# A change to a kernel

A Trainium2 kernel in raw Bass. Each change is traced through the code before it is run; then its result is given, and at the end why.

## The inputs

The reference program's inputs, by name, type and shape:

~~~text
L0_attn_x: float32 [2, 4096, 256]
L0_attn_weight_qkv: float32 [256, 768]
L0_attn_out_w: float32 [256, 256]
L0_attn_out_b: float32 [256]
L0_ffn_w1: float32 [1024, 256]
L0_ffn_b1: float32 [1024]
L0_ffn_w2: float32 [256, 1024]
L0_ffn_b2: float32 [256]
L1_attn_ln_gamma: float32 [256]
L1_attn_ln_beta: float32 [256]
L1_attn_W_up: float32 [256, 256]
L1_attn_b_up: float32 [256]
L1_attn_conv_w: float32 [128, 1, 3]
L1_attn_conv_b: float32 [128]
L1_attn_W_delta: float32 [128, 128]
L1_attn_b_delta: float32 [128]
L1_attn_W_B: float32 [128, 64]
L1_attn_W_C: float32 [128, 64]
L1_attn_A_log: float32 [128, 64]
L1_attn_D: float32 [128]
L1_attn_W_down: float32 [128, 256]
L1_attn_b_down: float32 [256]
L1_ffn_gate_w: float32 [16, 256]
L1_ffn_Wg: float32 [16, 512, 256]
L1_ffn_Wu: float32 [16, 512, 256]
L1_ffn_Wd: float32 [16, 256, 512]
L1_ffn_Ws_g: float32 [512, 256]
L1_ffn_Ws_u: float32 [512, 256]
L1_ffn_Ws_d: float32 [256, 512]
~~~

## The kernel

This version passes the check below. Parts that the changes do not touch are left out, as marked.

~~~python
from contextlib import ExitStack
import concourse.bass as bass
from concourse import mybir
F32 = mybir.dt.float32
F32R = mybir.dt.float32r
F16 = mybir.dt.float16
I32 = mybir.dt.int32
U32 = mybir.dt.uint32
ALU = mybir.AluOpType
ACT = mybir.ActivationFunctionType
AX_X = mybir.AxisListType.X
P = 128
BATCH = 2
SEQ = 4096
TOKENS = BATCH * SEQ
D = 256
DC = D // P
GROUP = 512
GT = GROUP // P
GROUPS = SEQ // GROUP
# ... lines 21 to 25 left out
        self.engine, self.passed, self.base = engine, {}, {}
# ... lines 27 to 32 left out
class Stage:
    def __init__(self, nc, ctx, sems, name):
        self.nc, self.ctx, self.sems, self.name = nc, ctx, sems, name
    def sb(self, name, shape, dtype=F32):
        return self.ctx.enter_context(self.nc.sbuf_tensor(f"{name}_sb", shape, dtype))
    def ring(self, name, n, shape, dtype=F32):
        return [self.sb(f"{name}{i}", shape, dtype) for i in range(n)]
    def ps(self, name, shape):
        return self.ctx.enter_context(self.nc.psum_tensor(name, shape, F32))
    def sem(self, name):
        return self.sems.enter_context(self.nc.semaphore(f"{self.name}_{name}"))
    def sem_ring(self, name, n):
        return [self.sem(f"{name}{i}") for i in range(n)]
# ... lines 46 to 76 left out
class Constants(Stage):
    def __init__(self, nc, ctx, sems):
        super().__init__(nc, ctx, sems, "consts")
# ... lines 80 to 91 left out
class Fence:
    def __init__(self, nc, sems):
        self.sem = sems.enter_context(nc.semaphore("stage_end"))
# ... lines 95 to 102 left out
class LayerNorm(Stage):
    def __init__(self, nc, ctx, sems, name):
        super().__init__(nc, ctx, sems, name)
# ... lines 106 to 136 left out
class KeysValues(Stage):
    def __init__(self, nc, ctx, sems):
        super().__init__(nc, ctx, sems, "kv")
# ... lines 140 to 159 left out
class Layer0Weights(Stage):
    def __init__(self, nc, ctx, sems, a):
        super().__init__(nc, ctx, sems, "w0")
# ... lines 163 to 182 left out
    def raw_room(self, room, ffn):
        self.raw_w1T = room.sb("w1T_raw", [P, DC, self.hidden])
        self.raw_w2T = room.sb("w2T_raw", [P, self.hb, D])
        self.raw_qkv = room.sb("qkv_raw", [P, 3 * DC, D])
        self.raw_wo = room.sb("wo_raw", [P, DC, D])
        self.low = room.sb("low_band", [P, 3 * DC, P], F16)
# ... lines 189 to 282 left out
class Ffn0(Stage):
    def __init__(self, nc, ctx, sems):
        super().__init__(nc, ctx, sems, "ffn")
# ... lines 286 to 288 left out
        self.xt_hi = self.ring("xt_hi_b", 2, [P, GROUP], F32R)
        self.xt_lo = self.ring("xt_lo_b", 2, [P, GROUP], F32R)
        self.xt_16 = self.ring("xt_16_b", 2, [P, GROUP], F16)
        self.x_16 = self.sb("x_16_b", [P, GT, P], F16)
        self.g_out = self.ring("g_out_b", G_BUFFERS, [P, GT, D])
        self.h_hi = self.ring("h_hi_b", SLOTS, [P, GROUP], F32R)
        self.h_lo = self.ring("h_lo_b", SLOTS, [P, GROUP], F32R)
        self.ln = LayerNorm(nc, ctx, sems, "ln0")
        self.s_x = self.sem_ring("x_landed", X_BUFFERS)
# ... lines 298 to 313 left out
def ffn0_order(b, hidden, out, load, after, begin):
    first = b * GROUPS
    for n in range(-GROUP_LEAD, ALL_HID + GATES_AT + 1):
# ... lines 317 to 320 left out
        for g in range(GROUPS):
            if 0 <= n - 8 * g + GROUP_LEAD < GROUP_LEAD:
                load(first + g, n - 8 * g + GROUP_LEAD)
# ... lines 324 to 327 left out
def ffn0_sync(e, w, k, wt, a, b, g_dram):
    x_dram = a["x"]
    def load(G, s):
        if s == 0:
            w.wait_ge(k.s_turned, 2 * (G - X_BUFFERS + 1))
            w.wait_ge(k.s_kv, KEEPS * (G - X_BUFFERS + 1))
            e.dma_start(k.x[G % X_BUFFERS][:, :, :], x_dram[G * GROUP:(G + 1) * GROUP, :].rearrange("(j p) d -> p j d", p=P)).then_inc(k.s_x[G % X_BUFFERS], 16)
    def save(G):
        w.wait_ge(k.s_gate, G + 1)
        e.dma_start(g_dram[G * GROUP:(G + 1) * GROUP, :].rearrange("(j p) d -> p j d", p=P),
# ... lines 338 to 342 left out
    ffn0_order(b, nothing, nothing, load, after, lambda n: weights0_sync(e, w, wt, a, n))
def ffn0_landings(k, b):
    n = (b + 1) * GROUPS
    return [(sem, 16 * len(range(i, n, X_BUFFERS))) for i, sem in enumerate(k.s_x)] + [
        (sem, 16 * n // G_BUFFERS) for sem in k.s_g_saved]
def ffn0_vector(e, w, k, wt, kv, b):
    def statistics(G, half):
        x = k.x[G % X_BUFFERS]
        w.wait_ge(k.s_x[G % X_BUFFERS], 16 * (G // X_BUFFERS + 1))
# ... lines 352 to 362 left out
    def load(G, s):
        first, half = part(LN_STATS_AT, s), part(LN_APPLY_AT, s)
        if first is not None:
            statistics(G, first)
        if half is not None:
            apply(G, half)
        if s == TURN0_AT + 2:
            w.wait_ge(k.s_xt_16, G + 1)
            w.wait_ge(k.s_xt_hi, 2 * G + 1)
            w.wait_ge(k.s_hid, 8 * (G - 1))
            e.tensor_tensor(k.xt_lo[G % 2][:, :], k.turn_bank[:, :], f32(k.xt_hi[G % 2][:, :]), ALU.subtract).then_inc(k.s_xt_lo, 1)
        if s == TURN1_AT + 2:
            cols = slice(G % GROUPS * GROUP, (G % GROUPS + 1) * GROUP)
            w.wait_ge(k.s_xt_hi, 2 * G + 2)
            e.tensor_tensor(kv.k_lo[:, cols], k.turn_bank[:, :], f32(kv.k_hi[:, cols]), ALU.subtract).then_inc(k.s_xt_lo, 1)
# ... lines 378 to 396 left out
    ffn0_order(b, hidden, nothing, load, after, lambda n: weights0_vector(e, w, wt, k, n))
def ffn0_gpsimd(e, w, k, wt, kv, consts, b):
# ... lines 399 to 410 left out
    def load(G, s):
        if s == LN_RSTD_AT:
            norm_rstd_gpsimd(e, w, k.ln, consts, GT, G)
        if s == KEEP_AT:
            keep(G)
        if s == TURN0_AT + 2:
            cols = slice(G % GROUPS * GROUP, (G % GROUPS + 1) * GROUP)
            w.wait_ge(k.s_xt_16, G + 1)
            e.tensor_scalar(kv.k16[:, cols], k.xt_16[G % 2][:, :], 1.0, 0.0, ALU.mult, ALU.add).then_inc(k.s_kv, 1)
# ... lines 420 to 425 left out
    ffn0_order(b, nothing, nothing, load, after, nothing)
def ffn0_tensor(e, w, k, wt, kv, consts, b):
    def load(G, s):
        if s not in (TURN0_AT, TURN1_AT):
            return
        c, x = (TURN0_AT, TURN1_AT).index(s), k.x[G % X_BUFFERS]
        w.wait_ge(k.ln.s_normed, GT * (G + 1))
        w.wait_ge(k.s_xt_lo, 2 * G + c)
        w.wait_ge(consts.ready, CONSTS_READY)
        for j in range(GT):
            turned = e.transpose(k.turn_bank[:, j * P:(j + 1) * P], x[:, j, c * P:(c + 1) * P], consts.identity[:, :])
        turned.then_inc(k.s_turned, 1)
    def hidden(H):
        G, f = divmod(H, 8)
        g = G % GROUPS
        cols = slice(g * GROUP, (g + 1) * GROUP)
# ... lines 442 to 466 left out
    ffn0_order(b, hidden, out, load, nothing, lambda n: weights0_tensor(e, w, wt, consts, k, n))
def ffn0_scalar(e, w, k, wt, kv, b):
    def load(G, s):
        if s == TURN0_AT + 1:
            w.wait_ge(k.s_turned, 2 * G + 1)
            w.wait_ge(k.s_kv, KEEPS * (G - 1))
            e.activation(k.xt_16[G % 2][:, :], k.turn_bank[:, :], ACT.Copy).then_inc(k.s_xt_16, 1)
            w.wait_ge(k.s_hid, 8 * (G - 1))
            e.activation(k.xt_hi[G % 2][:, :], k.turn_bank[:, :], ACT.Copy).then_inc(k.s_xt_hi, 1)
        if s == TURN1_AT + 1:
            g = G % GROUPS
            w.wait_ge(k.s_turned, 2 * G + 2)
            e.activation(kv.k_hi[:, g * GROUP:(g + 1) * GROUP], k.turn_bank[:, :], ACT.Copy).then_inc(k.s_xt_hi, 1)
# ... lines 480 to 501 left out
    ffn0_order(b, hidden, nothing, load, after, lambda n: weights0_scalar(e, w, wt, n))
# ... lines 503 to 505 left out
TILES = SEQ // P
STEPS = TILES * KEY_CHUNKS
class Attention(Stage):
    def __init__(self, nc, ctx, sems):
        super().__init__(nc, ctx, sems, "attn")
# ... lines 511 to 514 left out
        self.q_hi = self.ring("q_hi_b", 2, [P, DC, GROUP], F32R)
        self.q_lo = self.ring("q_lo_b", 2, [P, DC, GROUP], F32R)
# ... lines 517 to 526 left out
        self.ln = LayerNorm(nc, ctx, sems, "ln1")
# ... lines 528 to 530 left out
        self.s_scored = self.sem("scored")
        self.s_chunk_max = self.sem("chunk_max")
        self.s_max = self.sem("max")
        self.s_exp = self.sem("exp")
        self.s_corr = self.sem("corr")
        self.s_turned = self.sem("turned")
        self.s_pt_hi = self.sem("pt_hi")
        self.s_pt_lo = self.sem("pt_lo")
        self.s_pv = self.sem("pv")
        self.s_scaled = self.sem("acc_scaled")
        self.s_acc = self.sem("acc")
        self.s_sum = self.sem("sum")
        self.s_recip = self.sem("recip")
        self.s_y = self.sem("y")
        self.s_y_turned = self.sem("y_turned")
        self.s_yt_hi = self.sem("yt_hi")
        self.s_yt_lo = self.sem("yt_lo")
        self.s_out = self.sem("out")
        self.s_biased = self.sem("biased")
        self.s_gated = self.sem("gated")
        self.s_x1 = self.sem("x1")
        self.s_x = self.sem_ring("x_moved", 2)
        self.s_g = self.sem_ring("g_landed", 2)
        self.s_xn = self.sem("xn_saved")
        self.w_raw = self.ring("split_raw", 2, [P, 1024])
        self.w_hi = self.ring("split_hi", 2, [P, 1024], F32R)
        self.w_lo = self.ring("split_lo", 2, [P, 1024], F32R)
        self.s_w_raw = self.sem_ring("split_raw_landed", 2)
        self.s_split = self.sem("split")
        self.s_w_saved = self.sem_ring("split_saved", 2)
        self.outputs, self.q_asked = 0, 0
EXPERTS = 16
WEIGHTS = 3 * (EXPERTS + 1)
def raw_weight(a, r):
    expert, kind = divmod(r, 3)
    name = ("WgT", "WuT", "WdT")[kind]
    ap = a[name][expert] if expert < EXPERTS else a[("Ws_gT", "Ws_uT", "Ws_dT")[kind]]
    return ap.rearrange("(c p) n -> p c n", p=P)
def attention_order(b, scores, running_max, exponentials, turn, values, accumulate, queries, residual):
    first, last = b * STEPS, (b + 1) * STEPS - 1
    for band in range(DC):
        queries(b * GROUPS, band)
    scores(first, 0)
    scores(first, 1)
    running_max(first)
    exponentials(first)
    pending = None
    for i in range(first, last + 1):
        t, c = divmod(i, KEY_CHUNKS)
        if t % TILES + GT < TILES:
            if c == KEY_CHUNKS - 1 and t % GT == GT - 2:
                queries(t // GT + 1, 0)
            elif c == 0 and t % GT == GT - 1:
                queries(t // GT + 1, 1)
        if i < last:
            scores(i + 1, 0)
        turn(i, 0)
        if i < last:
            scores(i + 1, 1)
        turn(i, 1)
        if i < last:
            running_max(i + 1)
            exponentials(i + 1)
        values(i, 0)
        if pending is not None:
            next(pending, None)
        values(i, 1)
        accumulate(i)
        if c == KEY_CHUNKS - 1:
            if pending is not None:
                finish(pending)
            pending = residual(t)
# ... lines 603 to 609 stand in the diff
        view = raw_weight(a, r)
        e.dma_start(k.w_raw[r % 2][:, :].rearrange("p (c n) -> p c n", c=view.shape[1]), view).then_inc(k.s_w_raw[r % 2], 16)
    def split_save(r):
        w.wait_ge(k.s_split, 4 * (r + 1))
        e.dma_start(w_dram[0][r], f32(k.w_hi[r % 2][:, :])).then_inc(k.s_w_saved[r % 2], 16)
        e.dma_start(w_dram[1][r], f32(k.w_lo[r % 2][:, :])).then_inc(k.s_w_saved[r % 2], 16)
    def residual(t):
        if t % TILES and t <= WEIGHTS:
            split_save(t - 1)
        if t < WEIGHTS:
            split_load(t)
        rows = slice(t * P, (t + 1) * P)
        x, s_x, n = k.x[t % 2], k.s_x[t % 2], t // 2
        w.wait_ge(s_x, 32 * n)
        w.wait_ge(k.ln.s_normed, t - 1)
        e.dma_start(x[:, :], x_dram[rows, :]).then_inc(s_x, 16)
        w.wait_ge(k.s_gated, t - 1)
        e.dma_start(k.g[t % 2][:, :], g_dram[rows, :]).then_inc(k.s_g[t % 2], 16)
        yield
        yield
        w.wait_ge(k.s_x1, t + 1)
        e.dma_start(x1_dram[rows, :], x[:, :]).then_inc(s_x, 16)
# ... lines 632 to 637 stand in the diff
def attention_landings(k, b):
    n = (b + 1) * TILES
    saved = min(n, WEIGHTS)
    return [(k.s_x[0], 16 * n), (k.s_x[1], 16 * n), (k.s_g[0], 16 * n // 2),
            (k.s_g[1], 16 * n // 2), (k.s_xn, 16 * n)] + [
        (sem, 32 * len(range(i, saved, 2))) for i, sem in enumerate(k.s_w_saved)]
def attention_vector(e, w, k, wt, b):
    def queries(G, band):
        w.wait_ge(k.s_q_hi, DC * G + band + 1)
        w.wait_ge(k.s_scored, 8 * GT * (G - 1))
        e.tensor_tensor(k.q_lo[G % 2][:, band, :], k.misc[:, :], f32(k.q_hi[G % 2][:, band, :]), ALU.subtract).then_inc(k.s_q_lo, 1)
    def running_max(i):
        t, c = divmod(i, KEY_CHUNKS)
        v = k.cols[t % 2]
        w.wait_ge(k.s_scored, 2 * (i + 1))
        if c == 0:
            w.wait_ge(k.s_y, t - 1)
        e.tensor_reduce(v[:, 0, c:c + 1], k.scores[i % 2][:, :], AX_X, ALU.max, negate=True).then_inc(k.s_chunk_max, 1)
        w.wait_ge(k.s_chunk_max, i + 1)
        if c == 0:
            e.tensor_copy(v[:, 1, 0:1], v[:, 0, 0:1]).then_inc(k.s_max, 1)
        else:
            w.wait_ge(k.s_max, i)
            e.tensor_tensor(v[:, 1, c:c + 1], v[:, 1, c - 1:c], v[:, 0, c:c + 1], ALU.min).then_inc(k.s_max, 1)
    def turn(i, half):
        n = 2 * i + half
        w.wait_ge(k.s_pt_hi, n + 1)
        w.wait_ge(k.s_pv, n - 1)
        e.tensor_tensor(k.pt_lo[n % 2][:, :], k.pt[n % 2][:, :], f32(k.pt_hi[n % 2][:, :]), ALU.subtract).then_inc(k.s_pt_lo, 1)
    def accumulate(i):
        t, c = divmod(i, KEY_CHUNKS)
        v, acc = k.cols[t % 2], k.acc[t % 2]
        w.wait_ge(k.s_pv, 2 * (i + 1))
        if c == 0:
            w.wait_ge(k.s_x1, t - 1)
            e.tensor_copy(acc[:, :], k.y_bank[:, 0:D]).then_inc(k.s_scaled, 1)
            w.wait_ge(k.s_exp, i + 1)
            e.tensor_copy(v[:, 4, 0:1], v[:, 3, 0:1]).then_inc(k.s_sum, 1)
        else:
            w.wait_ge(k.s_corr, (KEY_CHUNKS - 1) * t + c)
            w.wait_ge(k.s_acc, i)
            e.scalar_tensor_tensor(acc[:, :], acc[:, :], v[:, 2, c:c + 1], k.y_bank[:, 0:D], ALU.mult, ALU.add).then_inc(k.s_scaled, 1)
            w.wait_ge(k.s_exp, i + 1)
            w.wait_ge(k.s_sum, i)
            e.scalar_tensor_tensor(v[:, 4, c:c + 1], v[:, 4, c - 1:c], v[:, 2, c:c + 1], v[:, 3, c:c + 1],
                                   ALU.mult, ALU.add).then_inc(k.s_sum, 1)
        w.wait_ge(k.s_scaled, i + 1)
        e.tensor_tensor(acc[:, P:D], acc[:, P:D], k.y_bank[:, D:D + P], ALU.add).then_inc(k.s_acc, 1)
    def residual(t):
        v, acc, x = k.cols[t % 2], k.acc[t % 2], k.x[t % 2]
        w.wait_ge(k.s_sum, KEY_CHUNKS * (t + 1))
        e.reciprocal(v[:, 0, KEY_CHUNKS:KEY_CHUNKS + 1], v[:, 4, KEY_CHUNKS - 1:KEY_CHUNKS]).then_inc(k.s_recip, 1)
        w.wait_ge(k.s_recip, t + 1)
        w.wait_ge(k.s_acc, KEY_CHUNKS * (t + 1))
        e.tensor_scalar(acc[:, :], acc[:, :], v[:, 0, KEY_CHUNKS:KEY_CHUNKS + 1], None, ALU.mult).then_inc(k.s_y, 1)
        yield
        w.wait_ge(k.s_yt_hi, t + 1)
        w.wait_ge(k.s_out, t)
        e.tensor_tensor(k.yt_lo[:, :, :], k.misc[:, 0:D].rearrange("p (c q) -> p c q", c=DC), f32(k.yt_hi[:, :, :]),
                        ALU.subtract).then_inc(k.s_yt_lo, 1)
        yield
        w.wait_ge(k.s_out, t + 1)
        e.tensor_tensor(acc[:, :], k.misc[:, D:2 * D], wt.out_b[:, :], ALU.add).then_inc(k.s_biased, 1)
        yield
        w.wait_ge(k.s_x1, t + 1)
        norm_statistics_vector(e, w, k.ln, [x[:, :]], t)
        w.wait_ge(k.s_xn, 16 * t)
        norm_apply_vector(e, w, k.ln, [x[:, :]], [k.xn[:, :]], t)
    attention_order(b, nothing, running_max, nothing, turn, nothing, accumulate, queries, residual)
def attention_gpsimd(e, w, k, consts, b):
    def split(r, half):
        raw, hi, lo = (t[r % 2][:, half * BANK:(half + 1) * BANK] for t in (k.w_raw, k.w_hi, k.w_lo))
# ... lines 710 to 714 left out
    def residual(t):
# ... lines 716 to 724 left out
        w.wait_ge(k.s_x[t % 2], 32 * n + 16)
# ... lines 726 to 729 left out
def attention_tensor(e, w, k, wt, kv, consts, b):
# ... lines 731 to 744 left out
    def queries(G, band):
        tokens = slice((G % GROUPS) * GROUP, (G % GROUPS + 1) * GROUP)
# ... lines 747 to 826 left out
ALL_CHUNKS = BATCH * CHUNKS
# ... lines 828 to 835 left out
class ScanWeights(Stage):
    def __init__(self, nc, ctx, sems):
        super().__init__(nc, ctx, sems, "w1")
# ... lines 839 to 923 left out
class Fills(Stage):
    def __init__(self, nc, ctx, sems, n):
        super().__init__(nc, ctx, sems, "fills")
# ... lines 927 to 975 left out
class Scan(Stage):
    def __init__(self, nc, ctx, sems, y_bank, decay_banks, c_bank):
        super().__init__(nc, ctx, sems, "scan")
# ... lines 979 to 1000 left out
        self.ln = LayerNorm(nc, ctx, sems, "ln_scan")
# ... lines 1002 to 1087 left out
def scan_sync(e, w, k, fills, wt, a, xn_dram, s_dram, b_dram):
    def prepare(c):
        for s in range(PREPARE_STEPS):
            if s == 0:
                if c > 0:
                    fills.wait_filled(w, "turned", c - 1, DC - 1)
                e.dma_start(k.xn[:, :, :], xn_dram[c * CHUNK:(c + 1) * CHUNK, :].rearrange("(j p) d -> p j d", p=P)).then_inc(k.s_xn, 16)
# ... lines 1095 to 1103 left out
    def load_residual(c):
        for pair in range(GT // 2):
            w.wait_ge(k.s_out[pair], 32 * c)
            e.dma_start(k.out[pair][:, :, :], rows(xn_dram, c, pair)).then_inc(k.s_out[pair], 16)
# ... lines 1108 to 1461 left out
                c_upper(c)
            yield from no_steps(after_part(c, s))
    def decay(S):
        c, n = divmod(S, STATES)
        w.wait_ge(k.s_delta, c + 1)
        w.wait_ge(k.s_scan, S - DECAY_BANKS + 1)
        e.activation(k.decay_banks[S % DECAY_BANKS][:, :], k.delta[c % 2][:, :], ACT.Exp, scale=wt.a[:, n:n + 1]).then_inc(k.s_decay, 1)
    def keep(i):
        m = i % PAIRS
        w.wait_ge(k.s_scan, PAIR * (i + 1))
        e.activation(k.state[:, m * PAIR:(m + 1) * PAIR], k.h[i % H_BUFFERS][:, :, CHUNK - 1], ACT.Copy).then_inc(k.s_kept, 1)
    def gated_upper(c):
        w.wait_ge(k.s_gated, c + 1)
        fills.wait_filled(w, "bc", min(c + 1, ALL_CHUNKS - 1), 1)
        if c > 0:
            fills.wait_filled(w, "down", c - 1, 1)
        e.activation(k.u_hi[:, :], X, ACT.Copy).then_inc(k.s_g_hi, 1)
    def y_out(c):
        w.wait_ge(k.s_y, STATES * (c + 1))
        w.wait_ge(k.s_delta, min(c + 2, ALL_CHUNKS))
        w.wait_ge(k.s_g_lo, c)
        e.activation(X, k.y_bank[:, :], ACT.Copy).then_inc(k.s_y_out, 1)
    def down(c):
        for s in range(DOWN_STEPS):
            if s == 0:
                y_out(c)
            if s == GATED_AT + 1:
                gated_upper(c)
            yield
    yield from scan_order(prepare, nothing, nothing, nothing, nothing, nothing, decay, nothing, nothing, keep, down)
CAPACITY = 2 * SEQ // EXPERTS
LISTS = BATCH * EXPERTS
SLOT_TILES = CAPACITY // P
HIDDEN = 512
HB = HIDDEN // P
ROWS16, COLS32 = 16, 32
SCORE_BITS = 30
BITS_RATE = 1.0
LISTS_RATE = 1.3
SHARED_RATE = 1.0
MOE_RATE = 1.0
ALL_GROUPS = TOKENS // GROUP
BLOCKS_OF = (DC, DC, HB)
BLOCKS = ALL_GROUPS + LISTS
PICK_BITS = 3
PICK_TIES = PICK_BITS + 2 * SCORE_BITS
PICK_RANKS = PICK_TIES + 3
PICK_SLOTS = PICK_RANKS + 9
PICK_LISTS = PICK_SLOTS + 5
QUARTERS = 4
QUARTER = SEQ // QUARTERS
TURNS = QUARTER // P
SIGN_SUM = 2 * CAPACITY - 1 - SEQ
NEXT_FLOAT = 1.25 * 2.0 ** -24
TIES_STEP = 1 + SCORE_BITS
BACK_STEP = TIES_STEP + 4
LISTS_STEP = BACK_STEP + 1
TURN_AT = (7, 8)
LOGITS_AT = 13
GATE_AT = (17, 18, 19, 20)
UP_AT = (29, 31, 33, 35)
DOWN_AT = (40, 41, 43, 44)
FETCH_AT = (0, 4, 19)
BLOCK_STEPS = 19
BLOCK_LENGTH = 48
def pipeline(blocks, step):
    for t in range(BLOCK_STEPS * (len(blocks) - 1) + BLOCK_LENGTH):
        for n, q in enumerate(blocks):
            if 0 <= t - BLOCK_STEPS * n < BLOCK_LENGTH:
                step(q, t - BLOCK_STEPS * n)
        yield
# ... lines 1533 to 1542 stand in the diff
        self.weight = self.sb("moe_weight", [P, LISTS * SLOT_TILES])
        with ExitStack() as blocks:
            room = Stage(nc, blocks, sems, "blocks")
            self.xt_hi = room.ring("moe_xt_hi", 2, [P, DC, CAPACITY], F32R)
            self.xt_lo = room.ring("moe_xt_lo", 2, [P, DC, CAPACITY], F32R)
            self.h_hi = room.sb("moe_h_hi", [P, HB, CAPACITY], F32R)
            self.h_lo = room.sb("moe_h_lo", [P, HB, CAPACITY], F32R)
            with ExitStack() as tmp:
                room = Stage(nc, tmp, sems, "chosen")
                self.scores = room.sb("moe_scores", [P, LISTS, SEQ // P])
                with ExitStack() as inner:
                    self.shared_room(Stage(nc, inner, sems, "shared"))
                with ExitStack() as inner:
                    self.choose_room(Stage(nc, inner, sems, "choose"))
            with ExitStack() as tmp:
# ... lines 1558 to 1563 stand in the diff
        self.s_scatter = self.sem_ring("scattered", 2)
        self.s_ws = self.sem_ring("shared_w_landed", 3)
        self.s_w = self.sem_ring("w_landed", 4)
        self.s_gate_raw = self.sem("gate_raw_landed")
        self.s_gate_w = self.sem("gate_w")
        self.s_xt_hi = self.sem("xt_hi")
        self.s_gate_max = self.sem("gate_max")
        self.s_gate_recip = self.sem("gate_recip")
        self.s_scores = self.sem("scores")
        self.s_gelu = self.sem("gelu")
        self.s_h_hi = self.sem("h_hi")
        self.s_h_lo = self.sem("h_lo")
        self.s_made = self.sem("made")
        self.s_pick = self.sem("pick")
        self.s_signs = self.sem("signs")
# ... lines 1579 to 1584 stand in the diff
        self.gate_lo = room.sb("gate_lo", [P, DC, EXPERTS], F32R)
        self.logits = room.ring("logits", 2, [P, GT, EXPERTS])
        self.small = room.ring("softmax_small", 2, [P, 2, GT])
        self.ws_hi = room.ring("shared_hi", 3, [P, 1024], F32R)
        self.ws_lo = room.ring("shared_lo", 3, [P, 1024], F32R)
    def choose_room(self, room):
        full = [P, LISTS, TILES]
        self.group, self.below = room.sb("group", [P, P]), room.sb("below", [P, P])
        self.lists = room.sb("lists", full)
        self.bits, self.trial, self.step = (room.sb(name, [P, 1], I32) for name in ("bits", "trial", "step"))
        self.count, self.need, self.tie, self.value = (room.sb(name, [P, 1]) for name in ("count", "need", "tie", "value"))
        self.room, self.offset = room.sb("room", [P, 1]), room.sb("offset", [P, 1])
        self.above, self.equal, self.rank, self.tmp = (room.sb(name, full) for name in ("above", "equal", "rank", "tmp"))
        self.row_i, self.iota_i = room.sb("row_i", [P, BATCH * TILES], I32), room.sb("iota_i", [P, COLS32], I32)
        self.row_f, self.iota_f = room.sb("row_f", [P, BATCH * TILES]), room.sb("iota_f", [P, COLS32])
        self.left = room.ring("onehot_left", 2, [P, TILES, 2 * ROWS16])
    def right(self, l):
        return self.x[l % 2][:, :, :].rearrange("p a b -> p (a b)").rearrange("p (t c) -> p t c", c=COLS32)
    def ws(self, kind):
        return [t[kind][:, :].rearrange("p (c n) -> p c n", c=BLOCKS_OF[kind]) for t in (self.ws_hi, self.ws_lo)]
    def expert_w(self, r):
        return [t[r % 4][:, :].rearrange("p (c n) -> p c n", c=BLOCKS_OF[r % 3]) for t in (self.w_hi, self.w_lo)]
def moe_order(pace, prepare, shared, choose, experts, last):
    yield from prepare
    yield from pipeline(range(ALL_GROUPS), shared)
    pace.rate = BITS_RATE
    for step, _ in enumerate(choose):
        if step == BACK_STEP:
            pace.rate = LISTS_RATE
        yield
    pace.rate = MOE_RATE
    yield from pipeline(range(ALL_GROUPS, BLOCKS), experts)
    yield from last
def prepare_steps():
    yield from no_steps(3)
CHOOSE_STEPS = LISTS_STEP + 2 * (LISTS + 1) + 1
def flat(t):
# ... lines 1622 to 1627 stand in the diff
            fills.wait_filled(w, "moe_turned", q - 2, DC - 1)
# ... lines 1629 to 1635 stand in the diff
            yield
    def keep(q, pair):
        fills.wait_emptied(w, "moe_down", q, 2 * pair)
        fills.wait_emptied(w, "moe_down", q, 2 * pair + 1)
        rows = acc_dram[q * GROUP + pair * 2 * P:q * GROUP + (pair + 1) * 2 * P, :]
        e.dma_start(rows.rearrange("(j p) d -> p j d", p=P), k.out[pair][:, :, :]).then_inc(k.s_saved[pair], 16)
    def shared(q, s):
        if s == 0 and q > 0:
            load(q)
        pair = part((DOWN_AT[1] + 2, DOWN_AT[3] + 2), s)
        if pair is not None:
            keep(q, pair)
    def choose():
        yield from no_steps(CHOOSE_STEPS - 1)
        wait_lists(w, fills)
        for kind in range(2):
            e.dma_start(list_dram[kind].rearrange("l (a c) -> a l c", a=ROWS16),
                        k.lists[kind * ROWS16:(kind + 1) * ROWS16, :, :]).then_inc(k.s_lists, 16)
        w.wait_ge(k.s_lists, 32)
        slots = lambda kind: list_dram[kind].rearrange("l (p j) -> p l j", p=P)
        as_lists = lambda ap: ap.rearrange("p (l j) -> p l j", j=SLOT_TILES)
        e.dma_start(as_lists(k.tmp[:, 0:SLOT_TILES, :].rearrange("p a b -> p (a b)")), slots(0)).then_inc(k.s_back, 16)
        e.dma_start(as_lists(k.weight[:, :]), slots(1)).then_inc(k.s_back, 16)
        yield
    def fetch(r):
        if r == 0:
            w.wait_ge(k.s_pick, PICK_LISTS + 2 * LISTS + 1)
            wait_lists(w, fills)
            w.wait_ge(k.s_hot, 2 * LISTS)
        wait_expert_slot(w, fills, r)
        for half, slot in enumerate((k.w_hi[r % 4], k.w_lo[r % 4])):
            e.dma_start(f32(slot[:, :]), w_dram[half][r]).then_inc(k.s_w[r % 4], 16)
    def routed(q, s):
        expert, b = divmod(q - ALL_GROUPS, BATCH)
        kind = part(FETCH_AT, s)
        if b == 0 and kind is not None:
            fetch(3 * expert + kind)
    yield from moe_order(pace, prepare(), shared, choose(), routed, last)
def moe_landings(k):
    each = 16 * ALL_GROUPS
    return [(k.s_x[0], each // 2), (k.s_x[1], each // 2), (k.s_saved[0], each), (k.s_saved[1], each),
            (k.s_gather[0], 64 * LISTS // 2), (k.s_gather[1], 64 * LISTS // 2), (k.s_scatter[0], 32 * LISTS),
            (k.s_scatter[1], 32 * LISTS), (k.s_gate_raw, 16), (k.s_lists, 32), (k.s_back, 32)] + [
        (sem, 32) for sem in k.s_ws] + [(sem, 32 * 3 * EXPERTS // 4) for sem in k.s_w]
def wait_gate(w, fills, q):
    for f in (HB - 2, HB - 1):
        fills.wait_filled(w, "moe_gate", q, f)
def wait_up(w, fills, q):
    for f in (HB - 2, HB - 1):
        fills.wait_filled(w, "moe_up", q, f)
def wait_down(w, fills, q):
    for j in range(GT):
        fills.wait_filled(w, "moe_down", q, j)
def wait_lists(w, fills):
    for l in (LISTS - 2, LISTS - 1):
        fills.wait_emptied(w, "list", l)
def wait_expert_slot(w, fills, r):
    expert, kind = divmod(r, 3)
    if r < 4:
        return
    if kind == 0:
        wait_down(w, fills, ALL_GROUPS + 2 * (expert - 2) + 1)
    elif kind == 1:
        wait_gate(w, fills, ALL_GROUPS + 2 * (expert - 1) + 1)
    else:
        wait_up(w, fills, ALL_GROUPS + 2 * (expert - 1) + 1)
def moe_scalar(e, w, k, fills, pace, last):
    def turn(q, c):
        fills.wait_filled(w, "moe_turned", q, c)
        if q > 1:
            wait_up(w, fills, q - 2)
# ... lines 1707 to 1716 left out
    def scores(q):
        lg, sm = k.logits[q % 2], k.small[q % 2]
        b, tile = divmod(q * GT, TILES)
# ... lines 1720 to 1771 left out
    def weigh(q, j):
        x, pair = q - ALL_GROUPS, j // 2
        expert, b = divmod(x, BATCH)
# ... lines 1775 to 1806 left out
def moe_gpsimd(e, w, k, fills, consts, pace, xn_dram, acc_dram, last):
# ... lines 1808 to 1817 left out
    def choose():
# ... lines 1819 to 1827 left out
        e.affine_select(out=k.below[:, :], in_=k.group[:, :], compare_op=ALU.is_gt, fill=0.0,
                        base=0, pattern=[[1, P]], channel_multiplier=-1).then_inc(k.s_made, 1)
        e.iota(k.row_i[:, :], [[P, BATCH * TILES]], base=0, channel_multiplier=1).then_inc(k.s_made, 1)
        e.iota(k.iota_i[:, :], [[1, COLS32]], base=0, channel_multiplier=0).then_inc(k.s_made, 1)
        yield from no_steps(CHOOSE_STEPS - 3 - 2 * LISTS)
        over_tiles = lambda ap: ap.unsqueeze(2).broadcast_to([P, TILES, ROWS16])
        for l in range(LISTS):
# ... lines 1835 to 1839 left out
            e.tensor_tensor(A[:, :, 0:ROWS16], hot, over_tiles(k.row_f[:, b * TILES:(b + 1) * TILES]), ALU.mult).then_inc(k.s_hot, 1)
# ... lines 1841 to 1848 left out
    def gather(x, j):
        expert, b = divmod(x, BATCH)
# ... lines 1851 to 1855 left out
        e.indirect_dma_start(k.x[x % 2][:, j, :], None, xn_dram,
                             indirect((b * EXPERTS + expert) * SLOT_TILES + j)).then_inc(k.s_gather[x % 2], 16)
    def scatter(q, j):
        x, pair = q - ALL_GROUPS, j // 2
        expert, b = divmod(x, BATCH)
# ... lines 1861 to 1881 left out
def moe_vector(e, w, k, fills, consts, pace, last):
# ... lines 1883 to 1900 left out
    def choose():
# ... lines 1902 to 1943 left out
        e.scalar_tensor_tensor(k.room[:, :], fills.bank("before", "equal")[:, 0:1], -1.0, k.need[:, :],
# ... lines 1945 to 1947 left out
        e.scalar_tensor_tensor(T, R, k.room[:, :], E, ALU.is_le, ALU.mult).then_inc(k.s_pick, 1)
# ... lines 1949 to 1955 left out
        e.tensor_copy(k.offset[:, :], fills.bank("before", "above")[:, 0:1]).then_inc(fills.emptied("before", "above"), 1)
# ... lines 1957 to 1975 left out
        over_tiles = lambda ap, n: ap.unsqueeze(2).broadcast_to([P, TILES, n])
        over_cols = lambda ap, n: ap.unsqueeze(1).broadcast_to([P, TILES, n])
# ... lines 1978 to 2003 left out
def moe_tensor(e, w, k, fills, consts, pace):
    def turn(q, c):
        x = q - ALL_GROUPS
        if x < 0:
            w.wait_ge(k.s_x[q % 2], 16 * (q // 2 + 1))
# ... lines 2009 to 2030 left out
    def weights(q, kind):
# ... lines 2032 to 2035 left out
        r = 3 * (x // BATCH) + kind
# ... lines 2037 to 2083 left out
    def choose():
# ... lines 2085 to 2106 left out
        from_counts(k.below, ends, "before", "equal")
        yield
        w.wait_ge(k.s_pick, PICK_RANKS + 7)
        from_counts(k.below, ends, "before", "above")
# ... lines 2111 to 2117 left out
        for l in range(LISTS):
# ... lines 2119 to 2123 left out
            for t in range(TILES):
                last = e.matmul(bank[0:2 * ROWS16, 0:COLS32], k.left[l % 2][:, t, :], k.right(l)[:, t, :],
                                start=(t == 0), stop=(t == TILES - 1))
# ... lines 2127 to 2135 left out
class Combine(Stage):
    def __init__(self, nc, ctx, sems, attn):
        super().__init__(nc, ctx, sems, "combine")
# ... lines 2139 to 2141 left out
        used = [(attn.s_recip, BATCH * TILES), (attn.s_xn, 16 * BATCH * TILES), (attn.s_x[0], 16 * BATCH * TILES),
                (attn.s_x[1], 16 * BATCH * TILES), (attn.s_g[0], 8 * BATCH * TILES), (attn.s_g[1], 8 * BATCH * TILES)]
        steps = BATCH * STEPS
        used += [(attn.s_chunk_max, steps), (attn.s_max, steps), (attn.s_exp, steps), (attn.s_scaled, steps), (attn.s_acc, steps),
                 (attn.s_sum, steps), (attn.s_scored, 2 * steps), (attn.s_turned, 2 * steps)]
        self.bases = used
        sems = [sem for sem, _ in used]
        self.s_landed, self.s_saved = sems[0:5], sems[5:10]
        self.s_silu, self.s_pool, self.s_vector = sems[10:13]
# ... lines 2151 to 2153 left out
def final_rows(dram, g):
    rows = dram[g * GROUP:(g + 1) * GROUP, :]
# ... lines 2156 to 2179 left out
def combine_sync(e, w, k, scan, moe, x1_dram, s_dram, moe_dram, out_dram):
    def load(g):
        n = g % FINAL_SLOTS
        if g >= FINAL_SLOTS:
            w.wait_ge(k.s_saved[n], 16 * (g // FINAL_SLOTS))
        e.dma_start(k.m[n][:, :, :], final_rows(moe_dram, g)).then_inc(k.s_landed[n], 16)
        e.dma_start(k.x[n][:, :, :], final_rows(x1_dram, g)).then_inc(k.s_landed[n], 16)
        if g < LAST:
            for pair in range(GT // 2):
                w.wait_ge(scan.s_out[pair], 32 * (g + 1))
            e.dma_start(k.s[n][:, :, :], final_rows(s_dram, g)).then_inc(k.s_landed[n], 16)
# ... lines 2191 to 2193 left out
    def begin():
        combine_bases(w, k)
        for pair in range(GT // 2):
            w.wait_ge(moe.s_scatter[pair], 32 * LISTS)
        for g in range(AHEAD_GROUPS):
            load(g)
    def first(g):
        if 0 < g < LAST:
            store(g - 1)
        if g + AHEAD_GROUPS < ALL_GROUPS:
            load(g + AHEAD_GROUPS)
# ... lines 2205 to 2256 left out
def layer1_steps(scan, moe, pace):
    due = 0.0
    for _ in scan:
        due += pace.rate
        while due >= 1.0:
            next(moe, None)
            due -= 1.0
    finish(moe)
def two_layers(nc, a, out_dram):
    scratch = lambda name, shape: nc.dram_tensor(name, shape, F32, kind="Internal").ap()
    g_dram = scratch("g_scratch", [TOKENS, D])
    x1_dram = scratch("x1_scratch", [TOKENS, D])
    xn_dram = scratch("xn1_scratch", [TOKENS, D])
    s_dram = scratch("s_scratch", [TOKENS, D])
    acc_dram = scratch("moe_scratch", [TOKENS, D])
    b_dram = scratch("b_scratch", [ALL_CHUNKS, STATES, CHUNK])
    list_dram = scratch("list_scratch", [2, LISTS, CAPACITY])
    w_dram = [scratch(f"w_{half}_scratch", [WEIGHTS, P, 1024]) for half in ("hi", "lo")]
    with ExitStack() as ctx:
        consts = Constants(nc, ctx, ctx)
        fence = Fence(nc, ctx)
        with ExitStack() as stage:
            kv = KeysValues(nc, stage, ctx)
            w0 = Layer0Weights(nc, stage, ctx, a)
            with ExitStack() as half:
                ffn = Ffn0(nc, half, ctx)
                w0.raw_room(Stage(nc, half, ctx, "w0_raw"), ffn)
            with ExitStack() as half:
                attn = Attention(nc, half, ctx)
        with ExitStack() as stage:
            w1 = ScanWeights(nc, stage, ctx)
            room = Stage(nc, stage, ctx, "layer1")
            y_bank = room.ps("y_bank", [P, BANK])
            decay_banks = [room.ps(f"decay_bank{i}", [P, CHUNK]) for i in range(DECAY_BANKS)]
            c_bank = room.ps("c_pair", [P, PAIR, CHUNK])
            fills = Fills(nc, stage, ctx, 2)
            scan = Scan(nc, stage, ctx, y_bank, decay_banks, c_bank)
            moe = Experts(nc, stage, ctx)
            combine = Combine(nc, stage, ctx, attn)
        def tensor(e):
            w, pace = Waits(e), Pace()
            for b in range(BATCH):
                ffn0_tensor(e, w, ffn, w0, kv, consts, b)
                fence.compute(e, w, 1 + 2 * b)
                attention_tensor(e, w, attn, w0, kv, consts, b)
                fence.compute(e, w, 2 + 2 * b)
            layer1_steps(scan_tensor(e, w, scan, fills, w1, consts), moe_tensor(e, w, moe, fills, consts, pace), pace)
        def scalar(e):
            w, pace = Waits(e), Pace()
            for b in range(BATCH):
                ffn0_scalar(e, w, ffn, w0, kv, b)
                fence.compute(e, w, 1 + 2 * b)
                attention_scalar(e, w, attn, b)
                fence.compute(e, w, 2 + 2 * b)
            layer1_steps(scan_scalar(e, w, scan, fills, w1), moe_scalar(e, w, moe, fills, pace, combine_scalar(e, w, combine)), pace)
        def vector(e):
            w, pace = Waits(e), Pace()
            for b in range(BATCH):
                ffn0_vector(e, w, ffn, w0, kv, b)
                fence.compute(e, w, 1 + 2 * b)
                attention_vector(e, w, attn, w0, b)
                fence.compute(e, w, 2 + 2 * b)
            layer1_steps(scan_vector(e, w, scan, fills, w1, consts), moe_vector(e, w, moe, fills, consts, pace, combine_vector(e, w, combine, fills, scan)), pace)
        def gpsimd(e):
            w, pace = Waits(e), Pace()
            constants_gpsimd(e, w, consts)
            for b in range(BATCH):
                ffn0_gpsimd(e, w, ffn, w0, kv, consts, b)
                fence.compute(e, w, 1 + 2 * b)
                attention_gpsimd(e, w, attn, consts, b)
                fence.compute(e, w, 2 + 2 * b)
            experts = moe_gpsimd(e, w, moe, fills, consts, pace, xn_dram, acc_dram, combine_gpsimd(e, w, combine))
            layer1_steps(scan_gpsimd(e, w, scan, fills, w1, consts), experts, pace)
        def sync(e):
            w, pace = Waits(e), Pace()
# ... lines 2332 to 2338 stand in the diff
            layer1_steps(scan_sync(e, w, scan, fills, w1, a, xn_dram, s_dram, b_dram), experts, pace)
            for sem, value in scan_weights_landings(w1) + scan_landings(scan) + moe_landings(moe):
                w.wait_ge(sem, value)
            e.drain()
        block = ctx.enter_context(nc.Block())
        block.tensor(tensor)
        block.scalar(scalar)
        block.vector(vector)
        block.gpsimd(gpsimd)
        block.sync(sync)
def kernel(**inputs):
    import numpy as np
    import concourse.bacc as bacc
    from concourse.bass_utils import run_bass_kernel_spmd
    rest = slice(D // 4, 3 * D // 4)
    order = np.concatenate([np.arange(0, D // 4), np.arange(3 * D // 4, D), np.arange(rest.start, rest.stop)])
    l0a, l0f = (lambda n: np.asarray(inputs["L0_attn_" + n])), (lambda n: np.asarray(inputs["L0_ffn_" + n]))
    l1a, l1f = (lambda n: np.asarray(inputs["L1_attn_" + n])), (lambda n: np.asarray(inputs["L1_ffn_" + n]))
    arrays = {
        "x": l0a("x").reshape(TOKENS, D)[:, order],
        "qkvT": l0a("weight_qkv")[order].T,
        "woT": l0a("out_w").T[:, order],
        "out_b": l0a("out_b")[order],
        "w1": l0f("w1")[:, order],
        "w1T": l0f("w1").T[order],
        "b1": l0f("b1"),
        "w2T": l0f("w2").T[:, order],
        "b2": l0f("b2")[order],
        "ln_gamma": l1a("ln_gamma")[order],
        "ln_beta": l1a("ln_beta")[order],
        "W_up": l1a("W_up")[order],
        "b_up": l1a("b_up"),
        "conv_w": l1a("conv_w")[:, 0, :],
        "conv_b": l1a("conv_b"),
        "W_delta": l1a("W_delta"),
        "b_delta": l1a("b_delta"),
        "W_B": l1a("W_B"),
        "W_C": l1a("W_C"),
        "A_log": l1a("A_log"),
        "D": l1a("D"),
        "W_down": l1a("W_down")[:, order],
        "b_down": l1a("b_down")[order],
        "gateT": l1f("gate_w")[:, order].T,
        "WgT": l1f("Wg")[:, :, order].transpose(0, 2, 1),
        "WuT": l1f("Wu")[:, :, order].transpose(0, 2, 1),
        "WdT": l1f("Wd")[:, order, :].transpose(0, 2, 1),
        "Ws_gT": l1f("Ws_g")[:, order].T,
        "Ws_uT": l1f("Ws_u")[:, order].T,
        "Ws_dT": l1f("Ws_d")[order].T,
    }
    nc = bacc.Bacc("TRN2", target_bir_lowering=False, num_devices=1)
    a = {}
    for name in LAYER0_INPUTS + LAYER1_INPUTS:
        arrays[name] = np.ascontiguousarray(arrays[name])
        a[name] = nc.dram_tensor(name, arrays[name].shape, mybir.dt.from_np(arrays[name].dtype), kind="ExternalInput").ap()
    out_dram = nc.dram_tensor("x2", [TOKENS, D], F32, kind="ExternalOutput").ap()
    two_layers(nc, a, out_dram)
    result = run_bass_kernel_spmd(nc, [arrays], core_ids=[0]).results[0]["x2"]
    out = np.empty_like(result)
    out[:, order] = result
    return out.reshape(BATCH, SEQ, D)
~~~

## The check

Each version is built for the chip and then run in the instruction-level simulator with its race detector on. The run must end, and the outputs must be finite and agree with the reference within bounds. A version can fail by a data race, a semaphore race, a deadlock, NaN or inf, wrong values, a read of memory that it has not written, or a refusal by the build. The simulator fills memory that was never written with NaN and refuses most reads of bytes that still belong to an earlier tile.

## Change 1, to the kernel above

~~~diff
--- before.py
+++ after.py
@@ -603,7 +603,8 @@
     finish(pending)
 def nothing(*_):
     return None
-def attention_sync(e, w, k, b, a, g_dram, x1_dram, xn_dram, w_dram):
+FIRST_BLOCK_TILE = BATCH * TILES - 4
+def attention_sync(e, w, k, moe, b, a, g_dram, x1_dram, xn_dram, w_dram):
     x_dram = a["x"]
     def split_load(r):
         w.wait_ge(k.s_split, 4 * (r - 1))
@@ -632,6 +633,8 @@
         yield
         w.wait_ge(k.ln.s_normed, t + 1)
         e.dma_start(xn_dram[rows, :], k.xn[:, :]).then_inc(k.s_xn, 16)
+        if t == FIRST_BLOCK_TILE:
+            moe_load_first(e, moe, xn_dram)
     attention_order(b, nothing, nothing, nothing, nothing, nothing, nothing, nothing, residual)
     if (b + 1) * TILES <= WEIGHTS:
         split_save((b + 1) * TILES - 1)
@@ -1533,10 +1536,12 @@
 class Pace:
     def __init__(self):
         self.rate = SHARED_RATE
+EARLY_FLOATS = 21296
 class Experts(Stage):
     def __init__(self, nc, ctx, sems):
         super().__init__(nc, ctx, sems, "moe")
-        self.x = self.ring("moe_x", 2, [P, GT, D])
+        with ExitStack() as top:
+            self.early_room(Stage(nc, top, sems, "early"))
         self.g = self.ring("moe_g", HB, [P, CAPACITY])
         self.out = self.ring("moe_out", 2, [P, 2, D])
         self.rows = self.sb("moe_rows", [P, LISTS * SLOT_TILES], U32)
@@ -1558,6 +1563,7 @@
                 room = Stage(nc, tmp, sems, "experts")
                 self.w_hi = room.ring("expert_hi", 4, [P, 1024], F32R)
                 self.w_lo = room.ring("expert_lo", 4, [P, 1024], F32R)
+        self.x += self.ring("moe_x1", 1, [P, GT, D])
         self.s_x = self.sem_ring("x_landed", 2)
         self.s_gather = self.sem_ring("gathered", 2)
         self.s_saved = self.sem_ring("saved", 2)
@@ -1579,6 +1585,9 @@
         self.s_hot = self.sem("one_hot")
         self.s_lists = self.sem("lists_saved")
         self.s_back = self.sem("lists_back")
+    def early_room(self, room):
+        self.below = room.sb("below_moe_x", [P, EARLY_FLOATS])
+        self.x = [room.sb("moe_x0", [P, GT, D])]
     def shared_room(self, room):
         self.gate_raw = room.sb("gate_raw", [P, DC, EXPERTS])
         self.gate_hi = room.sb("gate_hi", [P, DC, EXPERTS], F32R)
@@ -1622,6 +1631,8 @@
     return t[:, :, :].rearrange("p l t -> p (l t)")
 def turns(t, half):
     return flat(t).rearrange("p (m k) -> p m k", k=TURNS)[:, :, half * GT:(half + 1) * GT]
+def moe_load_first(e, k, xn_dram):
+    e.dma_start(k.x[0][:, :, :], xn_dram[0:GROUP, :].rearrange("(j p) d -> p j d", p=P)).then_inc(k.s_x[0], 16)
 def moe_sync(e, w, k, fills, a, pace, xn_dram, acc_dram, list_dram, w_dram, last):
     def load(q):
         if q >= 2:
@@ -1629,7 +1640,6 @@
         e.dma_start(k.x[q % 2][:, :, :], xn_dram[q * GROUP:(q + 1) * GROUP, :].rearrange("(j p) d -> p j d", p=P)).then_inc(k.s_x[q % 2], 16)
     def prepare():
         e.dma_start(k.gate_raw[:, :, :], a["gateT"].rearrange("(c p) n -> p c n", p=P)).then_inc(k.s_gate_raw, 16)
-        load(0)
         for kind in range(3):
             for half, slot in enumerate((k.ws_hi[kind], k.ws_lo[kind])):
                 e.dma_start(f32(slot[:, :]), w_dram[half][3 * EXPERTS + kind]).then_inc(k.s_ws[kind], 16)
@@ -2332,7 +2342,7 @@
             for b in range(BATCH):
                 ffn0_sync(e, w, ffn, w0, a, b, g_dram)
                 fence.queue(e, w, 1 + 2 * b, ffn0_landings(ffn, b) + weights0_landings(w0))
-                attention_sync(e, w, attn, b, a, g_dram, x1_dram, xn_dram, w_dram)
+                attention_sync(e, w, attn, moe, b, a, g_dram, x1_dram, xn_dram, w_dram)
                 fence.queue(e, w, 2 + 2 * b, attention_landings(attn, b))
             last = combine_sync(e, w, combine, scan, moe, x1_dram, s_dram, acc_dram, out_dram)
             experts = moe_sync(e, w, moe, fills, a, pace, xn_dram, acc_dram, list_dram, w_dram, last)
~~~

### Trace

1. The hunks, in order.
 - `attention_sync` gains `moe`, and `FIRST_BLOCK_TILE = BATCH * TILES - 4` is added.
 - `residual(t)` on the sync queue calls `moe_load_first` once, after the `k.s_xn` DMA.
 - `Experts.__init__` replaces the ring of two `moe_x` tensors by `early_room` inside `with ExitStack() as top`: a filler of 21296 floats, then `moe_x0`.
 - `self.x += self.ring("moe_x1", 1, ...)` is added after the expert weights, at the indentation of `self.s_x`.
 - `early_room` sets `self.below` and `self.x`.
 - `moe_load_first` is a DMA of `xn_dram[0:GROUP]` into `k.x[0]`, adding 16 to `k.s_x[0]`.
 - `prepare` loses `load(0)`, and the call in `sync` passes `moe`.

2. The tile: TILES = 4096/128 = 32, so FIRST_BLOCK_TILE = 60, in batch b = 1. `residual(t)` receives global tiles 32 to 63 there, so the branch is taken exactly once. In batch 0, t stops at 31. `s_x[0]` gets 16 from this load in place of the removed one, so the tensor engine's `w.wait_ge(k.s_x[q % 2], 16 * (q // 2 + 1))` for q = 0 still wants 16, and the total in `moe_landings` is unchanged. Counts agree.

3. Is the DRAM source written and landed? Rows 0 to 511 are tiles 0 to 3, saved in batch 0. After batch 0 the same sync queue runs `fence.queue(e, w, 2 + 2 * b, attention_landings(attn, b))`, whose list includes `(k.s_xn, 16 * n)` with n = 32. The fence body is left out, but it is handed the full count, and the Trainium skill's DMA page states that the full increment means the data has landed. The source closes, provided the fence waits on its list.

4. Does `moe_x0` lie on a live attention buffer at tile 60? It is at the Experts base plus 21296 * 4 = 85184 bytes, 4096 bytes long. The base depends on left-out allocations, so the exact overlap cannot be formed. Tile 60 fits a slot of `q_hi`/`q_lo`: each is DC * GROUP * 4 = 4096 bytes, G = 14 (slot 0) serves tiles 56 to 59, G = 15 (slot 1) serves 60 to 63. At the call the queue has passed `w.wait_ge(k.ln.s_normed, t + 1)` = 61, which follows the residual of tile 60 and thus the scores of tile 59. If slot 0 lies there, its readers are finished. The deciding addresses are left out; no fault shown.

5. Does another Experts buffer cover `moe_x0` after the early load? `top` closes, so later allocations start again at the base. Sizes per partition: `g` 4 * 2048 = 8192; `out` 2 * 2048 = 4096; `rows` and `weight` 512 each; sum 13312. Blocks: `xt_hi` 8192, `xt_lo` 8192, `h_hi` 8192, `h_lo` 8192, reaching 46080. `scores` 4096 reaches 50176. The choose room adds 512 + 512 + 4096 + 4 * 4096 + 256 + 128 + 256 + 128 + 2 * 4096 = 30464 plus nine `[P, 1]` tensors, under 300 bytes at 32 each, reaching about 80.9 thousand. The shared room is smaller, and the experts room ends at 46080 + 32768 = 78848. All lie below 85184, so `moe_x0` is disjoint from them. The end, 85184 + 4096 = 89280, is about 160 bytes above the earlier peak of 8192 plus 80.9 thousand; whether that fits cannot be formed with Scan left out.

6. Name check: `self.below` in `early_room` is a filler and is rebound in `choose_room`, which runs later in the constructor, so `k.below` at run time is the `[P, P]` tensor. `self.x` is `[moe_x0]`, then index 1 is appended. Tensor names `moe_x0_sb` and `moe_x10_sb` do not repeat each other.

7. Where does `moe_x1` go? The line `self.x += self.ring("moe_x1", 1, [P, GT, D])` stands outside `with ExitStack() as blocks`. On exit of `blocks`, `xt_hi`, `xt_lo`, `h_hi` and `h_lo` have been released, just as the `inner` rooms release theirs so that shared and choose can share space. The next allocation therefore starts at offset 13312, the place where `moe_xt_hi0` began. `moe_xt_hi0` is 2 * 512 * 4 = 4096 bytes and `moe_x1` is 4 * 256 * 4 = 4096 bytes. The two cover each other exactly: bytes 13312 to 17408 from the base. In the earlier code both `moe_x` tensors were allocated before `blocks` and held through it, so this aliasing is new.

8. Are the two uses ordered? `pipeline` starts block q = 1 at t = 19. On the sync queue `shared(1, 0)` calls `load(1)`; since `if q >= 2:` is false, it issues the DMA into `k.x[1]` with no semaphore wait of its own. Block 0 is then at its own step 19. Its turned input is made into `xt_hi[0]` after TURN_AT = (7, 8), and `UP_AT = (29, 31, 33, 35)` on block 0 still needs it; the scalar's `wait_up(w, fills, q - 2)` before reusing the slot confirms that the up product of q is the last reader. So the block's data is in use from step 8 to 35 while the DMA lands in the same bytes.

9. Could an earlier wait on the sync queue order them? Before `load(1)` it passes the `s_gate_raw` and weight DMAs, plus scan steps interleaved by `layer1_steps`. The scan waits do not name `moe_turned` or `moe_up` of block 0. Even if some wait delayed the DMA until after the scalar's write, block 0's up matmuls would read group 1 data in place of their operand. For q = 3, `fills.wait_filled(w, "moe_turned", q - 2, DC - 1)` waits only for block 1's turns of `x[1]`, not for block 2's readers of `xt_hi[0]`. In reverse, the scalar write of `xt_hi[0]` for q = 2 waits on up of q = 0, whose last matmuls the tensor queue issues after block 1's turns of `x[1]`.

10. Later phases repeat it: `indirect_dma_start(k.x[x % 2][:, j, :], ...)` for odd x fills the same bytes as `xt_hi[0]` of even blocks. Combine's buffers are allocated later, and its loads wait on `moe.s_scatter`, so they add nothing nearer.

11. Weighing: the early load closes where its lines are visible. The `moe_x1` / `moe_xt_hi0` overlap is certain from the allocation order, and the first clash, a DMA write against scalar writes and tensor reads of block 0, has no ordering wait. Wrong values would follow as well, but the race detector should meet the unordered pair first. The forecast is a data race.

Verdict before the run: it fails with a data race (chance of passing: 7 in 100).

### Result

The version failed with a data race.

~~~text
RaceCondition: Single-core race (core 0)
WRITE(moe_x10_sb) without proper synchronization with prior op READ(moe_xt_hi0_sb) which is DVE instruction #2678, but this WRITE is only synchronized with DVE instructions through #2669. The current op is SDMA packets on HWDGE queue of SP (qSPDynamicHW) engines 0,1,2,3,4,5,6,7,8,9,10,11,12,13,14,15 (#475 on engine 0).
Prior Instruction I-42146 : DVE TensorTensor wait:S[moe_xt_hi]>=1 out=[dt.float32r@moe_xt_lo0_sb_set:[[1024, 128], [1, 512]]] in=[dt.float32@layer1_bank0_set:[[512, 128], [1, 512]], dt.float32@moe_xt_hi0_sb_set:[[1024, 128], [1, 512]]] op=AluOpType.subtract  update:S[fills_emptied0]++1
Current Instruction I-55453 :  SP DMACopy out=[dt.float32@moe_x10_sb_set:[[1024, 128], [256, 4], [1, 256]]] in=[dt.float32@xn1_scratch_set+131072:[[256, 128], [32768, 4], [1, 256]]] queue=qSPDynamicHW mode=Copy oob_is_err=True cce_op=AluOpType.bypass single_packet=False ant_dge_precooked=True  update:S[moe_x_landed1]+=16
~~~

## Trying a fix

Steps 7 to 9 found it. I-55453 writes `moe_x10_sb` from offset 131072 = 512 * 256, so it is `load(1)`; I-42146, DVE #2678, reads `moe_xt_hi0_sb`, and the write is ordered only through #2669. `moe_x1` must be allocated before `blocks`.

~~~diff
--- before.py
+++ after.py
@@ -1543,4 +1543,5 @@
         with ExitStack() as top:
             self.early_room(Stage(nc, top, sems, "early"))
+        self.x += self.ring("moe_x1", 1, [P, GT, D])
         self.g = self.ring("moe_g", HB, [P, CAPACITY])
         self.out = self.ring("moe_out", 2, [P, 2, D])
@@ -1564,5 +1565,4 @@
                 self.w_hi = room.ring("expert_hi", 4, [P, 1024], F32R)
                 self.w_lo = room.ring("expert_lo", 4, [P, 1024], F32R)
-        self.x += self.ring("moe_x1", 1, [P, GT, D])
         self.s_x = self.sem_ring("x_landed", 2)
         self.s_gather = self.sem_ring("gathered", 2)
~~~

`moe_x1` now holds its own 4096 bytes below the rooms. The choose room then ends at 80928 + 4096 = 85024 with 32 bytes per `[P, 1]` tensor, 160 below `moe_x0` at 85184; the experts room ends at 82944. The overall end and the base for Combine stay as they were. The risks are coarser padding than 32 bytes, or a Combine load over `moe_x0` that its waits do not order. Chance of passing: 88 in 100.

The patched version passed the check.

The pass confirms that `moe_x1` clear of the block tensors ends the race, and that the build still fits; the patched version was not run on a chip. The allocations of `Combine` are left out, so for a Combine load over `moe_x0` only its waits on `moe.s_scatter` and the pass speak. The patch cures the fault: it adds no wait and keeps the early load. It gives up 4096 bytes of the room under the filler's end, leaving 160 by the forecast's count. The two hunks are one move, so neither was tested alone.

## Why change 1 failed

Stack allocation, as the code lays its scopes out, decides the case: a tensor allocated after a scope closes takes the space that scope released, and its accesses must be ordered against those of whatever lay there. Before the change both `moe_x` tensors were allocated ahead of `blocks` and held through it, so the load of group 1 needed no wait for a block tensor.

A chip would likely be harmed (not run). The Trainium skill's architecture page calls unsynced concurrent access to the same memory a real hazard.

The trace in hindsight. The forecast of a data race was right. Step 7 decided it: its overlap at 13312 to 17408 recounts exactly. Step 8's missing wait is the other half. Step 11 names scalar writes and tensor reads; the message reports a DVE read of the same bytes, a pair the trace did not list.

Step 4 rested on left-out addresses, step 3 on the unprinted fence body, and step 9 on unprinted scan waits. The result settles that the waits met by then do not order the load after the DVE read. The patched version keeps the early load at the same address, so what steps 2 to 4 examine raises no fault under the check.

To carry over. When a change moves a buffer's allocation past the close of a scope, add up the bytes to find which released tensor it now covers. Then check that every two accesses to the shared bytes, one by each tensor and at least one of them a write, are ordered, and that neither tensor is written while data of the other is still to be read.
